# A change to a kernel

A Trainium2 kernel in raw Bass. Each change is traced through the code before it is run; then its result is given, and at the end why.

## The inputs

The reference program's inputs, by name, type and shape:

~~~text
L0_attn_x: float32 [4, 512, 128]
L0_attn_Wq: float32 [128, 128]
L0_attn_bq: float32 [128]
L0_attn_Wk: float32 [128, 128]
L0_attn_bk: float32 [128]
L0_attn_Wv: float32 [128, 256]
L0_attn_bv: float32 [256]
L0_attn_Wg: float32 [128, 256]
L0_attn_bg: float32 [256]
L0_attn_Wo: float32 [256, 128]
L0_attn_bo: float32 [128]
L0_ffn_wqkv: float32 [2, 128, 1536]
L0_ffn_q_scale: float32 [2, 64]
L0_ffn_k_scale: float32 [2, 64]
L0_ffn_wo: float32 [2, 512, 128]
L0_ffn_ln_g: float32 [2, 128]
L0_ffn_ln_b: float32 [2, 128]
L0_ffn_w1: float32 [2, 128, 682]
L0_ffn_b1: float32 [2, 682]
L0_ffn_w2: float32 [2, 341, 128]
L0_ffn_b2: float32 [2, 128]
L1_attn_Wk: float32 [128, 128]
L1_attn_Wq: float32 [128, 128]
L1_attn_Wv: float32 [128, 128]
L1_attn_Wo: float32 [128, 128]
L1_attn_bo: float32 [128]
L1_attn_kln_g: float32 [8]
L1_attn_kln_b: float32 [8]
L1_attn_qln_g: float32 [8]
L1_attn_qln_b: float32 [8]
L1_ffn_w1_w: float32 [512, 128]
L1_ffn_w1_s: float32 [512]
L1_ffn_w2_w: float32 [512, 128]
L1_ffn_w2_s: float32 [512]
L1_ffn_h1_w: float32 [512, 512]
L1_ffn_h1_s: float32 [512]
L1_ffn_h2_w: float32 [512, 512]
L1_ffn_h2_s: float32 [512]
L1_ffn_w3_w: float32 [128, 512]
L1_ffn_w3_s: float32 [128]
~~~

## The kernel

This version passes the check below. Parts that the changes do not touch are left out, as marked.

~~~python
from contextlib import ExitStack
import concourse.bass as bass
from concourse import mybir
ALU = mybir.AluOpType
ACT = mybir.ActivationFunctionType
F32 = mybir.dt.float32
F32R = mybir.dt.float32r
I32 = mybir.dt.int32
BF16 = mybir.dt.bfloat16
AX = mybir.AxisListType.X
P = 128
S = 512
NT = 4
G = 8
D = 128
H1, K1, V1 = 16, 8, 16
H2, D2, WIN = 8, 64, 64
HID = 341
KB = [128, 128, 85]
H3, D3 = 16, 8
EPS = 1e-5
def offsets(parts):
    at, out = 0, {}
# ... lines 24 to 45 left out
def build(nc, x, wts, rows, consts, out):
    with ExitStack() as ctx:
# ... lines 48 to 54 left out
        xM = sb("x_tokens", [P, G, D])
        xi = sb("x_inner", [P, G, D])
# ... lines 57 to 69 left out
        gb3 = sb("gain_bias3", [P, 512])
# ... lines 71 to 78 left out
        def w_(name):
            a, n = WEIGHTS[name]
            return W[:, a:a + n]
        def r_(name):
            a, n = ROWS[name]
            return R[:, a:a + n]
# ... lines 85 to 120 left out
        gel2 = a2["qk"][:, 0:1024].rearrange("p (i d) -> p i d", i=2)
        hh2 = a2["qk"][:, 1024:4096].rearrange("p (b k s) -> p b k s", b=2, k=3)
# ... lines 123 to 136 left out
        QS = a3["QS"].rearrange("p (g h r) -> p g h r", g=G, h=H3)
        KS = a3["KS"].rearrange("p (g h r) -> p g h r", g=G, h=H3)
        vp = a3["vp"].rearrange("p (g h r) -> p g h r", g=G, h=H3)
# ... lines 140 to 153 left out
        banks = ctx.enter_context(nc.psum_tensor("bank", [P, 8 * 512], F32))
# ... lines 155 to 164 left out
        masks_ready = sem("masks_ready")
# ... lines 166 to 169 left out
        def counter(name):
            s = sem(name)
            cleared.append(s)
            return s
# ... lines 174 to 177 left out
        pool_step = counter("pool_step")
        pe_xT, xT_ready = counter("pe_xT"), counter("xT_ready")
        var_ready, rstd_ready = counter("var_ready"), counter("rstd_ready")
        xM_ready = counter("xM_ready")
# ... lines 182 to 188 left out
        (pads_ready, pe_hT, hT_ready, pe_q, pe_k, pe_v, sq_ready, ss_ready, rn_ready, qn_ready, swapped_ready,
         rot_ready, q_rotated, q_ready, pe_qT, pe_kT, qT_ready, kk_ready, vA_ready, pe_S, shift_ready, P_ready, pe_PT,
         PT2_ready, pe_O, o_ready, pe_oT, oT_ready, pe_wo2, xa_ready, pe_hs, hs_kept, hn_ready, pe_wg, pe_wa, gel_ready,
         hh_ready, xb2_ready, pe_w2, xf_ready) = (counter(n) for n in (
# ... lines 193 to 196 left out
             "xb2_ready", "pe_w2", "xf_ready"))
        vS_landed = [counter(f"vS_landed{i}") for i in range(4)]
        (strips_blank, centred3, pe_qkv3, cen3_ready, sq3_ready, ss3_read, v3_ready, scaled3, affine3, affine_step,
         strips_ready, pe_qS, pe_kS, qS_ready, kS_ready, pe_A, mx_ready, negmax_ready, pe_qS2, qS2_ready,
         pe_B, E_ready, pe_V, oS_ready, pe_oS, oN_ready, pe_oN, oNT_ready, pe_wo3, z3_ready) = (counter(n) for n in (
             "strips_blank", "centred3", "pe_qkv3", "cen3_ready", "sq3_ready", "ss3_read", "v3_ready", "scaled3",
             "affine3", "affine_step", "strips_ready", "pe_qS", "pe_kS", "qS_ready", "kS_ready", "pe_A", "mx_ready",
             "negmax_ready", "pe_qS2", "qS2_ready", "pe_B", "E_ready", "pe_V", "oS_ready", "pe_oS", "oN_ready",
             "pe_oN", "oNT_ready", "pe_wo3", "z3_ready"))
# ... lines 206 to 211 stand in the diff
        place = {}
        last = [None] * 8
        turn = [4]
        def take(pe, key, until, bank=None):
            if bank is None:
                bank = turn[0] % 7
                turn[0] += 1
            for s, v in last[bank] or []:
                pe.wait_ge(s, v)
            last[bank] = until
            place[key] = bank
            return psum[bank]
        def held(key):
            return psum[place[key]]
# ... lines 226 to 228 left out
        def pair_end(eng, it):
            eng.drain().then_inc(arrived, 1)
# ... lines 231 to 247 left out
        K_AT = {NG * u: u + 1 for u in range(G - 1)}
        V_AT = {NG * u + LAG + 1 + i: (u, i) for u in range(G) for i in range(NG)}
# ... lines 250 to 260 stand in the diff
        END = max(HEADS_AT) + 1
        NORMED3_AT = max(FINISHED_AT) + 1
# ... lines 263 to 265 left out
        for n in range(2 * G):
            total[n % 4] += 16
            vS_count[n] = total[n % 4]
# ... lines 269 to 274 stand in the diff
                 "kv": 6, "yT": 6, "wo1": 7}
        CENTRED1 = 6
        BANK2 = {"hT": 3, "q": 0, "k": 1, "v": 2, "hs": 3, "qT": 4, "kT": 5, "oT": 3, "PT": (6, 2), "S": (4, 5),
                 "wo2": 3, "O": (6, 2)}
        def tile(t):
            return slice(1 + t * P, 1 + (t + 1) * P)
        block = ctx.enter_context(nc.Block())
        @block.tensor
        def _(pe):
            def transposes(bank, sources, n=None):
                for i, src in enumerate(sources):
                    mm = pe.transpose(bank[:, i * P:(i + 1) * P], src, ident)
                return mm
            def features(c, b, ready, count, bank=None):
                bank = take(pe, ("xT", c), [(xT_ready, c + 1)], bank=bank)
                pe.wait_ge(ready, count)
                transposes(bank, [xM[:, 4 * b + t, :] for t in range(NT)]).then_inc(pe_xT, 1)
# ... lines 292 to 295 left out
            def project_heads(g):
# ... lines 297 to 299 left out
                for k in range(2):
                    mm = pe.matmul(bank[:, 0:P], yT1[:, g % 2, k * P:(k + 1) * P],
                                   w_("wo1")[:, k * P:(k + 1) * P], start=(k == 0), stop=(k == 1))
                mm.then_inc(pe_wo1, 1)
            def retention():
# ... lines 305 to 312 left out
                def values_gates(b):
                    pe.wait_ge(centred1, CENTRED1)
                    for t in range(NT):
                        g = 4 * b + t
                        bank = take(pe, ("vg", g), [(gate_pre, g + 1)], bank=BANK1["vg"][g])
                        pe.matmul(bank[:], hT[:, b, tile(t)], w_("vg1"), start=True, stop=True).then_inc(pe_vg, 1)
# ... lines 319 to 331 left out
                def outputs(g):
# ... lines 333 to 342 left out
                    for r in range(4):
                        pe.wait_ge(PT1_ready, 4 * g + r + 1)
                        for c in range(4):
                            mm = pe.matmul(bank[32 * c:32 * c + 32, r * P:(r + 1) * P], v1[:, g, 4 * r + c, :],
# ... lines 347 to 377 left out
            def window_layer(l):
                src = xM if l == 0 else xi
                def window_features(b):
                    i = 4 * l + b
                    bank = take(pe, ("hT", i), [(hT_ready, i + 1)], bank=BANK2["hT"])
                    if l == 0:
                        pe.wait_ge(xM_ready, NT * (b + 1))
                    else:
                        pe.wait_ge(xf_ready, NT * (b + 1))
                    transposes(bank, [src[:, 4 * b + j, :] for j in range(NT)]).then_inc(pe_hT, 1)
                for s in range(G + 5):
                    def project(n, j, name, done, until):
                        b, t = divmod(n % G, NT)
                        bank = take(pe, (name, n), [until], bank=BANK2[name])
                        pe.matmul(bank[:], hT[:, b, t * P:(t + 1) * P], w_(f"qkv2_{l}")[:, 512 * j:512 * j + 512],
                                  start=True, stop=True).then_inc(done, 1)
                    g = s
                    if g < G:
                        n = G * l + g
                        b, t = divmod(g, NT)
# ... lines 398 to 400 left out
                            pe.wait_ge(hT_ready, 4 * l + b + 1)
                        project(n, 0, "q", pe_q, (swapped_ready, 2 * n + 1))
# ... lines 403 to 408 stand in the diff
                        pe.wait_ge(xa_ready, n + 1)
                        bank = take(pe, ("hs", n), [(hs_kept, n + 1)], bank=BANK2["hs"])
                        mm = pe.matmul(bank[:, 0:64], c_("shift"), xi[:, g, 64:P], start=True, stop=(g % NT == 0))
                        if g % NT:
                            mm = pe.matmul(bank[:, 0:64], c_("carry"), xi[:, g - 1, 64:P], start=False, stop=True)
                        mm.then_inc(pe_hs, 1)
# ... lines 415 to 433 left out
                    if 0 <= g < G:
# ... lines 435 to 437 left out
                        transposes(bank, [o2[:, g % 2, 2 * i:2 * i + 2, :].rearrange("p h d -> p (h d)")
                                          for i in range(4)]).then_inc(pe_oT, 1)
# ... lines 440 to 447 left out
                    if 0 <= g < G:
# ... lines 449 to 460 left out
                        for m in range(4):
                            for half in range(2):
                                rows, bank = slice(64 * half, 64 * half + 64), held(("S", n, half))
                                for w in range(2):
                                    mm = pe.matmul(bank[64 * w:64 * w + 64, m * P:(m + 1) * P],
# ... lines 466 to 468 left out
                                if m == 3:
                                    mm.then_inc(pe_S, 1)
                    g = s - 3
                    if 0 <= g < G:
# ... lines 473 to 475 left out
                        for k in range(4):
                            mm = pe.matmul(bank[:, 0:P], oT2[:, g % 2, k, :],
                                           w_(f"wo2_{l}")[:, k * P:(k + 1) * P], start=(k == 0), stop=(k == 3))
                        mm.then_inc(pe_wo2, 1)
                    g = s - 2
                    if 0 <= g < G:
# ... lines 482 to 484 left out
                        for c in range(2):
                            pe.wait_ge(PT2_ready, 2 * n + c + 1)
                            bank = take(pe, ("O", n, c), [(o_ready, 2 * n + c + 1)], bank=BANK2["O"][c])
                            for i in range(4):
                                h = 4 * c + i
                                for w, v in ((0, vS2), (1, vA2)):
                                    mm = pe.matmul(bank[64 * w:64 * w + 64, 65 * i:65 * i + 65],
                                                   PT2[:, g % 2, h, 64 * w:64 * w + 64], v[:, n % 4, h, :],
                                                   start=True, stop=True)
# ... lines 494 to 519 stand in the diff
                n = G * l + g
                b, t = divmod(g, NT)
                i = 4 * l + 2 + b
                if t == 0:
                    take(pe, ("hT", i), [(hT_ready, i + 1)], bank=7)
                pe.wait_ge(hn_ready, n + 1)
                mm = pe.transpose(held(("hT", i))[:, t * P:(t + 1) * P], hn2[:, g % 2, :], ident)
                mm.then_inc(pe_hT, 1)
            def causal():
# ... lines 529 to 534 left out
                def features3(b):
                    bank = take(pe, ("xT", 2 + b), [(xT_ready, 2 + b + 1)], bank=6)
                    pe.wait_ge(xM_ready, G + NT * (b + 1))
                    transposes(bank, [xM[:, 4 * b + t, :] for t in range(NT)]).then_inc(pe_xT, 1)
# ... lines 539 to 542 left out
                def q_strips(u):
                    pe.wait_ge(strips_ready, NT * (u // 4 + 1))
                    bank = take(pe, ("qS", u), [(qS_ready, u + 1)], bank=6)
                    transposes(bank, strip_sources(QS, u)).then_inc(pe_qS, 1)
                def k_strips(u):
                    pe.wait_ge(strips_ready, NT * (u // 4 + 1))
                    bank = take(pe, ("kS", u), [(kS_ready, u + 1)], bank=6)
                    transposes(bank, strip_sources(KS, u)).then_inc(pe_kS, 1)
                def shifted_strips(u):
                    pe.wait_ge(negmax_ready, u + 1)
                    bank = take(pe, ("qS2", u), [(qS2_ready, u + 1)], bank=6)
                    transposes(bank, strip_sources(QS, u)).then_inc(pe_qS2, 1)
# ... lines 555 to 564 left out
                def first_pass(fills):
# ... lines 566 to 577 left out
                    for f in fills:
                        u, group, p = fill_of(f)
                        for n in range(2):
                            for t, at in A_GROUPS[group]:
                                mm = masked(psum[2 * place["A", f] + n], at + t * P)
                        mm.then_inc(pe_A, 1)
                def second_pass(fills):
                    for f in fills:
# ... lines 586 to 589 left out
                        for n in range(2):
                            rows = slice(64 * p + 32 * n, 64 * p + 32 * n + 32)
                            for t, at in B_GROUPS[group]:
                                mm = pe.matmul(psum[2 * i + n][:, at:at + (NT - t) * P],
                                               kS[rows, u % 3, t * P:(t + 1) * P], qS2[rows, u % 2, t * P:S],
                                               start=(at == 0), stop=True, skip_group_check=True)
                        mm.then_inc(pe_B, 1)
                def values(u, group):
# ... lines 598 to 602 left out
                    for t, at in B_GROUPS[group]:
                        for h in range(4):
                            mm = pe.matmul(psum[7][32 * h:32 * h + 32, t * P:S], vp[:, 4 * b + t, 4 * quad + h, :],
                                           PT3[group][:, h, at:at + (NT - t) * P],
                                           start=(t == 0), stop=(t == 2), skip_group_check=True)
                    mm.then_inc(pe_V, 1)
# ... lines 609 to 612 left out
                def gather(b):
                    pe.wait_ge(oN_ready, 4 * (b + 1))
                    bank = take(pe, ("oN", b), [(oNT_ready, b + 1)], bank=6)
                    transposes(bank, [oN3[:, 4 * b + t, :, :].rearrange("p h d -> p (h d)") for t in range(NT)])\
                        .then_inc(pe_oN, 1)
                def finish(g, bank=None):
                    b, t = divmod(g, NT)
                    pe.wait_ge(oNT_ready, b + 1)
                    bank = take(pe, ("wo3", g), [(z3_ready, g + 1)], bank=bank)
# ... lines 622 to 635 stand in the diff
                        project(PROJECT_AT[s], 6)
                    if s in Q2_AT:
                        shifted_strips(Q2_AT[s])
# ... lines 639 to 662 left out
            def hidden(b, k, places=(None, None)):
                pe.wait_ge(xT_ready, 4 + b + 1)
                i = 4 * b + k
                for name, done, until, at in (("f1", pe_f1, silu_ready, places[0]), ("f2", pe_f2, h0_ready, places[1])):
                    bank = take(pe, (name, i), [(until, i + 1)], bank=at)
                    pe.matmul(bank[:], w_(name)[:, k * P:(k + 1) * P], hT[:, b, 1:S + 1],
                              start=True, stop=True).then_inc(done, 1)
            def mlp():
                def wide(name, src, have, done, until, b, ks):
                    pe.wait_ge(have, 4 * (b + 1))
                    for k in ks:
                        i = 4 * b + k
                        bank = take(pe, (name, i), [(until, i + 1)])
                        for c in range(4):
                            mm = pe.matmul(bank[:], w_(name)[:, 512 * c + k * P:512 * c + (k + 1) * P],
                                           src[:, b, c, :], start=(c == 0), stop=(c == 3))
                        mm.then_inc(done, 1)
                def narrow(b):
                    pe.wait_ge(h2_ready, 4 * (b + 1))
                    for t in range(NT):
                        g = NT * b + t
                        bank = take(pe, ("w3", g), [(z4_scaled, g + 1)])
                        for c in range(4):
                            mm = pe.matmul(bank[:, 0:P], h04[:, b, c, t * P:(t + 1) * P],
                                           w_("w3")[:, c * P:(c + 1) * P], start=(c == 0), stop=(c == 3))
                        mm.then_inc(pe_w3, 1)
# ... lines 689 to 700 left out
            with pe.Fori(0, 2) as it:
                retention()
                pe.wait_ge(consts_loaded[2], 16)
                for l in range(2):
# ... lines 705 to 712 stand in the diff
        @block.vector
        def _(dve):
            steps = [0]
            def link(ins):
                steps[0] += 1
                ins.then_inc(dve_step, 1)
                dve.wait_ge(dve_step, steps[0])
            def norm_stats(k, parts):
                for i, part in enumerate(parts):
                    link(dve.bn_stats(stats[:, 6 * i:6 * i + 6], part))
                link(dve.bn_aggr(meanvar[:, k % 4, :], stats[:, 0:6 * len(parts)]))
                dve.tensor_scalar(vareps[:, k % 4:k % 4 + 1], meanvar[:, k % 4, 1:2], EPS, None, ALU.add)\
                    .then_inc(var_ready, 1)
            def norm_apply(k, dst, src):
                dve.wait_ge(rstd_ready, k + 1)
                return dve.tensor_scalar(dst, src, meanvar[:, k % 4, 0:1], rstd[:, k % 4:k % 4 + 1],
                                         ALU.subtract, ALU.mult)
# ... lines 730 to 737 left out
            def residual(g):
                dve.wait_ge(pe_wo1, g + 1)
                dve.wait_ge(xb1_ready, 1)
                if g >= 2:
                    dve.wait_ge(xM_ready, g - 1)
# ... lines 743 to 746 left out
            def retention_normed(g):
                norm_apply(LN1 + g, xM[:, g, :], z1[:, g % 2, :]).then_inc(xM_ready, 1)
# ... lines 749 to 832 left out
            def gated_hidden(l, b, kb):
                i, K = 3 * (2 * l + b) + kb, KB[kb]
                dve.wait_ge(gel_ready, i + 1)
                dve.wait_ge(pe_wa, i + 1)
                dve.scalar_tensor_tensor(out=hh2[0:K, b, kb, :], in0=held(("wa", i))[0:K, :],
                                         scalar=w_(f"b1_{l}")[0:K, kb:kb + 1], in1=gel2[0:K, i % 2, :],
                                         op0=ALU.add, op1=ALU.mult).then_inc(hh_ready, 1)
            def window_layer(l):
# ... lines 841 to 846 left out
                def shifted_stats(g):
                    n = G * l + g
                    dve.wait_ge(pe_hs, n + 1)
# ... lines 850 to 855 left out
                def shifted_normed(g):
                    norm_apply(first + g, hn2[:, g % 2, 0:64], xi[:, g, 0:64])
                    norm_apply(first + g, hn2[:, g % 2, 64:P], hn2[:, g % 2, 64:P]).then_inc(hn_ready, 1)
                for s in range(G + 5):
# ... lines 860 to 864 left out
                    if g < G:
                        n = G * l + g
                        t = g % NT
                        if n < 3:
# ... lines 869 to 874 stand in the diff
                        dve.tensor_scalar(ss2[:, g % 2, :], ss2[:, g % 2, :], 1e-24, None, ALU.max)\
                            .then_inc(ss_ready, 1)
# ... lines 877 to 879 left out
                        for i, name in enumerate("qk"):
# ... lines 881 to 892 left out
                        if g in FIRST_TILES:
                            dve.wait_ge(swapped_ready, 2 * n + 2)
                            dve.tensor_tensor(straight2, straight2, swapped2, ALU.add).then_inc(rot_ready, 1)
# ... lines 896 to 899 left out
                            for half, done in ((1, qn_ready), (0, q_ready)):
                                at = slice(512 * half, 512 * half + 512)
                                ins = dve.tensor_tensor(qk2[:, g % 2, at].rearrange("p (h d) -> p h d", d=D2),
# ... lines 903 to 905 left out
                                ins.then_inc(done, 1)
# ... lines 907 to 924 left out
                    if 0 <= g < G:
                        n = G * l + g
                        if n >= 2:
                            dve.wait_ge(pe_oT, n - 1)
                        for c in range(2):
                            dve.wait_ge(pe_O, 2 * n + c + 1)
                            o = held(("O", n, c))[:, 0:260].rearrange("p (h d) -> p h d", h=4)
                            rs = a2["rs"][:, 4 * c:4 * c + 4].unsqueeze(2)
# ... lines 933 to 958 stand in the diff
                link(dve.tensor_reduce(a2["rn"], qk, AX, ALU.add))
                link(dve.tensor_scalar(mean, mean, 1.0 / D3, None, ALU.mult))
                dve.tensor_tensor(qk, qk, mean.to_broadcast([P, 32, D3]), ALU.subtract).then_inc(centred3, 1)
            def causal():
                def stats3(g):
                    dve.wait_ge(sq3_ready, g + 1)
                    ss = a3["ss"]
                    dve.tensor_reduce(ss, sq3[:, g % 2], AX, ALU.add).then_inc(ss3_read, 1)
                    dve.wait_ge(ss3_read, g + 1)
                    link(dve.tensor_scalar(var3[:, g % NT, :], ss, 1.0 / D3, EPS, ALU.mult, ALU.add))
                def roots():
                    v, y = a3["z"][:, 0:128], a3["rs"]
                    half, t = a3["z"][:, 128:256], a3["t"]
                    link(dve.tensor_single_scalar(y.bitcast(I32), v.bitcast(I32), 1, ALU.arith_shift_right))
                    link(dve.tensor_scalar(y.bitcast(I32), y.bitcast(I32), -1.0, float(0x5F3759DF),
                                           ALU.mult, ALU.add))
                    link(dve.tensor_scalar(half, v, -0.5, None, ALU.mult))
                    for _ in range(3):
                        link(dve.tensor_tensor(t, y, y, ALU.mult))
                        link(dve.tensor_tensor(t, t, half, ALU.mult))
                        link(dve.scalar_tensor_tensor(out=y, in0=t, scalar=1.5, in1=y, op0=ALU.add, op1=ALU.mult))
                def scale(g):
# ... lines 981 to 987 stand in the diff
                    else:
                        ins.then_inc(scaled3, 1)
                def low(g):
                    dve.wait_ge(hi_placed, g + 1)
                    n = cen3[:, g % NT]
                    if g == 0:
                        dve.wait_ge(strips_blank, 2)
                    dve.tensor_tensor(QS[:, g, :, 16:24], n[:, 0:16, :], QS[:, g, :, 0:8], ALU.subtract)
                    dve.tensor_tensor(KS[:, g, :, 8:16], n[:, 16:32, :], KS[:, g, :, 0:8], ALU.subtract)\
                        .then_inc(strips_ready, 1)
                def maxima(f):
# ... lines 999 to 1001 left out
                    for t, at in A_GROUPS[group]:
                        ins = dve.tensor_reduce(mx3[:, u % 2, t, 2 * p:2 * p + 2], scores[:, :, at:at + (t + 1) * P],
                                                AX, ALU.max)
                    ins.then_inc(mx_ready, 1)
# ... lines 1006 to 1025 left out
                def finish(g):
                    dve.wait_ge(pe_wo3, g + 1)
                    dve.wait_ge(xb3_ready, 1)
                    if g >= 2:
                        dve.wait_ge(xM_ready, 2 * G + g - 1)
                    dve.tensor_tensor(z3[:, g % 2, :], held(("wo3", g))[:, 0:P], xi[:, g, :], ALU.add)\
                        .then_inc(z3_ready, 1)
                    dve.wait_ge(z3_ready, g + 1)
                    norm_stats(LN3 + g, [z3[:, g % 2, :]])
                    if g % NT:
                        norm_apply(LN3 + g - 1, xM[:, g - 1, :], z3[:, (g - 1) % 2, :]).then_inc(xM_ready, 1)
# ... lines 1037 to 1046 stand in the diff
                        if f % NF == NF - 1:
                            negated(f // NF)
                    if s in STATS_AT:
                        stats3(STATS_AT[s])
                        if STATS_AT[s] == G - 1:
                            roots()
                    for g in SCALE_AT.get(s, ()):
                        scale(g)
# ... lines 1055 to 1058 left out
                    if s == NORMED3_AT:
                        norm_apply(LN3 + NT - 1, xM[:, NT - 1, :], z3[:, (NT - 1) % 2, :]).then_inc(xM_ready, 1)
# ... lines 1061 to 1067 left out
                norm_apply(LN3 + G - 1, xM[:, G - 1, :], z3[:, (G - 1) % 2, :]).then_inc(xM_ready, 1)
# ... lines 1069 to 1075 left out
            def mlp():
                for i in range(4, 8):
                    hidden(i)
                for g in range(G):
# ... lines 1080 to 1087 left out
                    if g >= 1:
                        norm_apply(LN4 + g - 1, xi[:, g - 1, :], z4[:, (g - 1) % 2, :]).then_inc(out_ready, 1)
                norm_apply(LN4 + G - 1, xi[:, G - 1, :], z4[:, (G - 1) % 2, :]).then_inc(out_ready, 1)
            def centre_values():
                dve.wait_ge(loaded[0], 16)
                dve.wait_ge(rows_loaded[0], 16)
                done = 0
# ... lines 1095 to 1118 left out
        def _(act):
# ... lines 1120 to 1129 left out
            def retention():
# ... lines 1131 to 1138 left out
                def expand(b):
                    act.wait_ge(qkT_ready, 4 if b else 1)
                    act.wait_ge(consts_loaded[1], 16)
                    for c in range(4):
                        ins = act.activation(qx1[b][:, c, :], qT1[:, b, :], ACT.Copy, scale=c_("headmask")[:, c:c + 1])
# ... lines 1144 to 1160 left out
            def window_layer(l):
# ... lines 1162 to 1166 left out
                for s in range(G + 3):
# ... lines 1168 to 1190 left out
                    if 0 <= g < G:
# ... lines 1192 to 1196 left out
                        ins = evac(kk2[:, g % 2, :, 64:192], src)
                        if g % NT < NT - 1:
                            ins = evac(kk2[:, (g + 1) % 2, :, 0:64], src[:, :, 64:P])
                        ins.then_inc(kk_ready, 1)
# ... lines 1201 to 1205 left out
                    if 0 <= g < G:
                        n = G * l + g
                        act.wait_ge(pe_oT, n + 1)
# ... lines 1209 to 1212 left out
                    if 0 <= g < G:
                        n = G * l + g
                        if n >= 2:
                            act.wait_ge(pe_O, 2 * (n - 1))
# ... lines 1217 to 1221 left out
                    if 0 <= g < G:
# ... lines 1223 to 1225 left out
                        for c in range(2):
                            act.wait_ge(shift_ready, 2 * n + c + 1)
                            for m in range(4):
                                h = 2 * m + c
# ... lines 1230 to 1251 stand in the diff
                    bank = held(("qkv3", g))
                    if g >= NT:
# ... lines 1254 to 1257 left out
                    act.activation(sq3[:, g % 2].rearrange("p h d -> p (h d)"), bank[:, 0:256], ACT.Square)\
                        .then_inc(sq3_ready, 1)
# ... lines 1260 to 1266 stand in the diff
                    evac(KS[:, g, :, 0:8].bitcast(F32R), n[:, 16:32, :])
                    evac(KS[:, g, :, 16:24].bitcast(F32R), n[:, 16:32, :]).then_inc(hi_placed, 1)
# ... lines 1269 to 1300 left out
                act.wait_ge(strips_blank, 2)
                for g in range(NT):
                    projected(g)
                for g in range(NT):
                    place_high(g)
# ... lines 1306 to 1312 stand in the diff
                    for g in HIGH_AT.get(s, ()):
                        place_high(g)
# ... lines 1315 to 1333 left out
            def hidden(i):
# ... lines 1335 to 1337 left out
                act.activation(silu4[:, i % 2, :], held(("f1", i))[:], ACT.Silu,
                               scale=w_("s4")[:, i % 4:i % 4 + 1]).then_inc(silu_ready, 1)
            def mlp():
                def wide(name, dst, done, ready, at, b, ks):
                    for k in ks:
                        i = 4 * b + k
                        act.wait_ge(done, i + 1)
                        act.activation(dst[:, b, k, :], held((name, i))[:], ACT.Gelu,
                                       scale=w_("s4")[:, at + k:at + k + 1]).then_inc(ready, 1)
# ... lines 1347 to 1368 left out
        def _(pool):
            def root(k):
                pool.wait_ge(var_ready, k + 1)
                pool.tensor_tensor(rstd[:, k % 4:k % 4 + 1], vareps[:, k % 4:k % 4 + 1], neghalf[:], ALU.pow)\
                    .then_inc(rstd_ready, 1)
            def tables():
# ... lines 1375 to 1382 left out
                for l in range(2):
                    gains = r_(f"qs{l}").rearrange("p (k d) -> p k d", k=4)
                    for k in range(4):
                        ins = pool.tensor_tensor(table2[:, l, k % 2, :, k // 2, :], rot2[:, k, :, :],
                                                gains[:, k:k + 1, :].to_broadcast([P, NT, D2]), ALU.mult)
                ins.then_inc(tables_ready, 1)
            def retention():
                pool.memset(v1[:, :, :, V1 + 1:32], 0.0)
                pool.memset(state[:, :, :, V1 + 1:32], 0.0)
                pool.drain().then_inc(pads1_ready, 1)
                for b in range(2):
                    pool.wait_ge(x_first[b], 16)
                for b in range(2):
# ... lines 1396 to 1398 left out
                    for side, dst in ((0, qT1), (1, kT1)):
                        pool.wait_ge(qk1_scaled, 4 * b + 2 * side + 2)
                        pool.tensor_tensor(dst[:, b, :], scaled1[:, 2 * side, :], scaled1[:, 2 * side + 1, :],
                                           ALU.add).then_inc(qkT_ready, 1)
                tables()
                for s in range(G):
# ... lines 1405 to 1407 left out
                    if g < G:
# ... lines 1409 to 1416 left out
                        pool.tensor_tensor(grstd1[:, g % 2, :], gvar1[:, g % 2, :],
                                           neghalf[:].to_broadcast([P, H1]), ALU.pow).then_inc(grstd_ready, 1)
                    if s >= 3 and s - 3 < G:
                        root(LN1 + s - 3)
            def pads():
# ... lines 1422 to 1424 left out
                pool.drain().then_inc(settle, 1)
                pool.memset(vS2[:, :, :, D2:D2 + 1], 1.0)
                pool.memset(vA2[:, :, :, D2:D2 + 1], 1.0)
                pool.drain().then_inc(pads_ready, 1)
            def window_layer(l):
                for s in range(G + 4):
                    if l == 0 and s < 3:
# ... lines 1432 to 1437 stand in the diff
                        pool.wait_ge(ss_ready, n + 1)
                        pool.tensor_tensor(rn2[:, g % 2, :], ss2[:, g % 2, :], neghalf[:].to_broadcast([P, 16]),
                                           ALU.pow).then_inc(rn_ready, 1)
                        if g not in FIRST_TILES:
                            pool.wait_ge(rn_ready, n + 1)
                            for half, rotated, done, seen in ((1, rot_ready, qn_ready, pe_kT),
                                                              (0, q_rotated, q_ready, pe_qT)):
                                at = slice(512 * half, 512 * half + 512)
                                pool.wait_ge(swapped_ready, 2 * n + 1 + half)
                                pool.tensor_tensor(straight2[:, at], straight2[:, at], swapped2[:, at], ALU.add)\
                                    .then_inc(rotated, 1)
                                pool.wait_ge(rotated, n + 1)
                                if n >= 2:
                                    pool.wait_ge(seen, n - 1)
                                pool.tensor_tensor(qk2[:, g % 2, at].rearrange("p (h d) -> p h d", d=D2),
# ... lines 1453 to 1487 stand in the diff
                    for t, at in B_GROUPS[group]:
                        diagonal = PT3[group][:, 2 * p:2 * p + 2, at:at + P]
# ... lines 1490 to 1495 stand in the diff
                    for f in fills_b(s):
                        keep(f)
                    if s in FINISHED_AT:
                        root(LN3 + FINISHED_AT[s])
                for g in range(NT, G):
                    root(LN3 + g)
            pool.wait_ge(masks_loaded, 16)
            pool.tensor_copy(later_bf[:],
                             arena[:, STAGING:STAGING + MASKS_WIDTH]).then_inc(masks_ready, 1)
# ... lines 1505 to 1516 left out
        def _(sp):
            sp.dma_start(C[:, 0:CONST_CUTS[1]], consts[:, 0:CONST_CUTS[1]]).then_inc(consts_loaded[0], 16)
            for b in range(2):
                sp.dma_start(xM[:, 4 * b:4 * b + 4, :], x[b].rearrange("(t p) d -> p t d", p=P)).then_inc(x_first[b], 16)
# ... lines 1521 to 1625 left out
    half = np.arange(0, D2, 2, dtype=f32)
# ... lines 1627 to 1630 left out
    scale = base[None, :].astype(np.float64) ** ((pos - S // 2) / float(WIN // 2))[:, None]
    scale = np.concatenate([scale, scale], 1)
# ... lines 1633 to 1654 left out
~~~

## The check

Each version is built for the chip and then run in the instruction-level simulator with its race detector on. The run must end, and the outputs must be finite and agree with the reference within bounds. A version can fail by a data race, a semaphore race, a deadlock, NaN or inf, wrong values, a read of memory that it has not written, or a refusal by the build. The simulator fills memory that was never written with NaN and refuses most reads of bytes that still belong to an earlier tile.

## Change 1, to the kernel above

~~~diff
--- before.py
+++ after.py
@@ -206,6 +206,7 @@
         xb3_ready = counter("xb3_ready")
         hi_placed = counter("hi_placed")
         kept3 = counter("kept3")
+        shifted3 = counter("shifted3")
         (pe_f1, pe_f2, silu_ready, h0_ready, pe_h1, h1_ready, pe_h2, h2_ready, pe_w3, z4_scaled, out_ready) = (
             counter(n) for n in ("pe_f1", "pe_f2", "silu_ready", "h0_ready", "pe_h1", "h1_ready", "pe_h2",
                                  "h2_ready", "pe_w3", "z4_scaled", "out_ready"))
@@ -250,11 +251,12 @@
         OUT_AT = {NG * u + LAG + NG: u for u in range(G)}
         HEADS_AT = {NG * u + LAG + NG + 1: u for u in range(G)}
         WEIGHTED_AT = HEADS_AT
-        PROJECT_AT = {0: 4, 1: 5, 2: 6, 3: 7}
-        STATS_AT = {1: 4, 2: 5, 3: 6, 4: 7}
-        SCALE_AT = {5: (4, 5), 6: (6, 7)}
-        HIGH_AT = {6: (4, 5), 7: (6, 7)}
-        LOW_AT = {7: (4, 5), 8: (6, 7)}
+        FEATURES3_AT = 1
+        PROJECT_AT = {1: 4, 2: 5, 3: 6, 4: 7}
+        STATS_AT = {2: 4, 3: 5, 4: 6, 5: 7}
+        SCALE_AT = {6: (4, 5), 7: (6, 7)}
+        HIGH_AT = {7: (4, 5), 8: (6, 7)}
+        LOW_AT = {8: (4, 5), 9: (6, 7)}
         GATHER_AT = NG * 3 + LAG + NG + 2
         FINISH_AT = {GATHER_AT + 1 + g: g for g in range(NT)}
         FINISHED_AT = {s + 1: g for s, g in FINISH_AT.items()}
@@ -269,6 +271,10 @@
             if n % NT < NT - 1:
                 total[(n + 1) % 4] += 16
         FIRST_TILES = (0,)
+        WIDEN = ((0, 1), (4, 5), (0, 1))
+        NARROW = {(0, 0): (6, 2, 3, 6), (0, 1): (4, 5, 6, 7), (1, 0): (6, 2, 3, 6), (1, 1): (7, 7, 7, 7)}
+        def side_by_side(l, b):
+            return len(set(NARROW[l, b])) == 1
         SECOND_AT = (3, 0)
         LN1, LN2, LN3, LN4 = 0, 8, 32, 40
         BANK1 = {"xT": (4, 5), "qk1": (0, 1, 2, 3), "vg": (4, 5, 6, 7, 5, 6, 7, 4), "kM": (4, 5), "oT1": 4, "o1": 5,
@@ -403,6 +409,8 @@
                         project(n, 1, "k", pe_k, (swapped_ready, 2 * n + 2))
                         if n < 2:
                             gathered(G - 2 + n)
+                        if n == G:
+                            narrowed(0, 1)
                     g = s - 4
                     if 0 <= g < G:
                         n = G * l + g
@@ -494,26 +502,29 @@
                             mm.then_inc(pe_O, 1)
                     if s >= 5:
                         normed(l, s - 5)
-                    if s >= G + 2:
-                        widen(l, 0, s - G - 2)
+                    if G < s < G + 4:
+                        widen(l, 0, s - G - 1)
             def gelu_layer(l):
+                narrowed(l, 0)
                 for kb in range(3):
                     widen(l, 1, kb)
-                for g in range(G):
-                    n = G * l + g
-                    b, t = divmod(g, NT)
-                    if t == 0:
-                        pe.wait_ge(hh_ready, 3 * (2 * l + b) + 3)
-                    bank = take(pe, ("w2", n), [(xf_ready, n + 1)])
+            def narrowed(l, b):
+                pe.wait_ge(hh_ready, 3 * (2 * l + b) + 3)
+                for t in range(NT):
+                    n = G * l + NT * b + t
+                    at = t * P if side_by_side(l, b) else 0
+                    if t == 0 or not side_by_side(l, b):
+                        bank = take(pe, ("w2", n), [(xf_ready, n + NT if side_by_side(l, b) else n + 1)],
+                                    bank=NARROW[l, b][t])
                     for kb, K in enumerate(KB):
-                        mm = pe.matmul(bank[:, 0:P], hh2[0:K, b, kb, t * P:(t + 1) * P],
+                        mm = pe.matmul(bank[:, at:at + P], hh2[0:K, b, kb, t * P:(t + 1) * P],
                                        w_(f"w2_{l}")[0:K, kb * P:(kb + 1) * P], start=(kb == 0), stop=(kb == 2))
                     mm.then_inc(pe_w2, 1)
             def widen(l, b, kb):
                 i, K = 3 * (2 * l + b) + kb, KB[kb]
                 pe.wait_ge(hT_ready, 4 * l + 2 + b + 1)
-                for name, at, done, until in (("wg", HID, pe_wg, gel_ready), ("wa", 0, pe_wa, hh_ready)):
-                    bank = take(pe, (name, i), [(until, i + 1)])
+                for j, (name, at, done, until) in enumerate((("wg", HID, pe_wg, gel_ready), ("wa", 0, pe_wa, hh_ready))):
+                    bank = take(pe, (name, i), [(until, i + 1)], bank=WIDEN[kb][j])
                     pe.matmul(bank[0:K, :], w_(f"w1_{l}")[:, at + kb * P:at + kb * P + K],
                               hT[:, b, 1:S + 1], start=True, stop=True).then_inc(done, 1)
             def normed(l, g):
@@ -622,14 +633,17 @@
                     pe.matmul(bank[:, 0:P], hT[:, b, tile(t)], w_("wo3"), start=True, stop=True).then_inc(pe_wo3, 1)
                 pe.wait_ge(centred3, 1)
                 features3(0)
+                pe.wait_ge(strips_blank, 2)
+                pe.wait_ge(masks_ready, 1)
                 pe.wait_ge(xT_ready, 3)
                 for g in range(NT):
                     project(g, g)
+                narrowed(1, 1)
                 q_strips(0)
                 k_strips(0)
                 for s in range(END):
                     first_pass(fills_a(s))
-                    if s == 0:
+                    if s == FEATURES3_AT:
                         features3(1)
                     if s in PROJECT_AT:
                         pe.wait_ge(xT_ready, 4)
@@ -705,8 +719,6 @@
                     pe.wait_ge(loaded[2 + l], 16)
                     window_layer(l)
                     gelu_layer(l)
-                pe.wait_ge(strips_blank, 2)
-                pe.wait_ge(masks_ready, 1)
                 causal()
                 mlp()
                 pair_end(pe, it)
@@ -869,6 +881,8 @@
                             residual(G - 3 + n)
                         if n < 4:
                             retention_normed(G - 4 + n)
+                        if n == G:
+                            fed_forward(0, 1)
                         dve.wait_ge(sq_ready, 2 * n + 2)
                         link(dve.tensor_reduce(ss2[:, g % 2, :], sq2.rearrange("p (h d) -> p h d", d=D2),
                                                AX, ALU.add))
@@ -933,26 +947,34 @@
                             link(dve.reciprocal(rs, o[:, :, D2:D2 + 1]))
                             dve.tensor_tensor(o2[:, g % 2, 4 * c:4 * c + 4, :], o[:, :, 0:D2],
                                               rs.to_broadcast([P, 4, D2]), ALU.mult).then_inc(o_ready, 1)
-                    if s >= G + 3:
-                        gated_hidden(l, 0, s - G - 3)
+                    if s >= G + 2:
+                        gated_hidden(l, 0, s - G - 2)
             def gelu_layer(l):
-                gated_hidden(l, 0, 2)
-                for kb in range(3):
+                fed_forward(l, 0)
+                gated_hidden(l, 1, 0)
+                if l == 1:
+                    fed_normed(NT - 1)
+                for kb in range(1, 3):
                     gated_hidden(l, 1, kb)
-                last_norm = LN2 + 2 * G
-                dve.wait_ge(xb2_ready, l + 1)
-                for g in range(G):
+            def fed_normed(g):
+                norm_apply(LN2 + 2 * G + g, xM[:, g, :], xi[:, g, :]).then_inc(xM_ready, 1)
+            def fed_forward(l, b):
+                dve.wait_ge(xb2_ready, 2 * l + b + 1)
+                for t in range(NT):
+                    g = NT * b + t
                     n = G * l + g
-                    dve.wait_ge(pe_w2, n + 1)
-                    dve.tensor_tensor(xi[:, g, :], held(("w2", n))[:, 0:P], xi[:, g, :], ALU.add)\
-                        .then_inc(xf_ready, 1)
+                    if side_by_side(l, b):
+                        dve.wait_ge(pe_w2, G * l + NT * (b + 1))
+                        fed = held(("w2", G * l + NT * b))[:, t * P:(t + 1) * P]
+                    else:
+                        dve.wait_ge(pe_w2, n + 1)
+                        fed = held(("w2", n))[:, 0:P]
+                    dve.tensor_tensor(xi[:, g, :], fed, xi[:, g, :], ALU.add).then_inc(xf_ready, 1)
                     if l == 1:
                         dve.wait_ge(xf_ready, n + 1)
-                        norm_stats(last_norm + g, [xi[:, g, :]])
-                        if g >= 1:
-                            norm_apply(last_norm + g - 1, xM[:, g - 1, :], xi[:, g - 1, :]).then_inc(xM_ready, 1)
-                if l == 1:
-                    norm_apply(last_norm + G - 1, xM[:, G - 1, :], xi[:, G - 1, :]).then_inc(xM_ready, 1)
+                        norm_stats(LN2 + 2 * G + g, [xi[:, g, :]])
+                        if t:
+                            fed_normed(g - 1)
             def centre_weights():
                 qk = w_("qkv3")[:, 0:256].rearrange("p (h d) -> p h d", h=32)
                 mean = a2["rn"].unsqueeze(2)
@@ -981,7 +1003,7 @@
                     dve.wait_ge(cen3_ready, g + 1)
                     n, flat = cen3[:, g % NT], cen3[:, g % NT].rearrange("p h d -> p (h d)")
                     ins = dve.tensor_tensor(n, n, rs3[:, g % NT, :].unsqueeze(2).to_broadcast([P, 32, D3]), ALU.mult)
-                    if g < NT:
+                    if g < 2:
                         link(ins)
                         link(dve.tensor_tensor(flat, flat, gb3[:, 0:256], ALU.mult))
                         dve.tensor_tensor(flat, flat, gb3[:, 256:512], ALU.add).then_inc(affine3, 1)
@@ -1037,10 +1059,12 @@
                 for g in range(NT):
                     stats3(g)
                 roots()
-                for g in range(NT):
+                for g in (2, 3, 0, 1):
                     scale(g)
                 for g in range(NT):
                     low(g)
+                fed_forward(1, 1)
+                fed_normed(G - 1)
                 for s in range(END):
                     for f in fills_a(s):
                         maxima(f)
@@ -1230,22 +1254,25 @@
                                 ins = act.activation(sm2[:, g % 2, h, :], held(("S", n, c))[:, m * P:(m + 1) * P],
                                                      ACT.Exp, bias=a2["nb"][:, 4 * c + m:4 * c + m + 1], scale=1.0)
                             ins.then_inc(P_ready, 1)
+                    if s > G:
+                        gelu(l, 0, s - G - 1)
             def normed_features(l, b):
                 i = 4 * l + 2 + b
                 act.wait_ge(pe_hT, (2 + G) * l + 2 + NT * (b + 1))
                 act.activation(hT[:, b, 1:S + 1], held(("hT", i))[:], ACT.Identity,
                                bias=w_(f"ln2_{l}")[:, 1:2], scale=w_(f"ln2_{l}")[:, 0:1]).then_inc(hT_ready, 1)
+            def gelu(l, b, kb):
+                i, K = 3 * (2 * l + b) + kb, KB[kb]
+                act.wait_ge(pe_wg, i + 1)
+                if i >= 2:
+                    act.wait_ge(hh_ready, i - 1)
+                act.activation(gel2[0:K, i % 2, :], held(("wg", i))[0:K, :], ACT.Gelu,
+                               bias=w_(f"b1_{l}")[0:K, 3 + kb:4 + kb], scale=1.0).then_inc(gel_ready, 1)
             def gelu_layer(l):
-                for b in range(2):
-                    for kb, K in enumerate(KB):
-                        if (b, kb) == (0, 2):
-                            normed_features(l, 1)
-                        i = 3 * (2 * l + b) + kb
-                        act.wait_ge(pe_wg, i + 1)
-                        if i >= 2:
-                            act.wait_ge(hh_ready, i - 1)
-                        act.activation(gel2[0:K, i % 2, :], held(("wg", i))[0:K, :], ACT.Gelu,
-                                       bias=w_(f"b1_{l}")[0:K, 3 + kb:4 + kb], scale=1.0).then_inc(gel_ready, 1)
+                gelu(l, 0, 2)
+                normed_features(l, 1)
+                for kb in range(3):
+                    gelu(l, 1, kb)
             def causal():
                 def projected(g):
                     act.wait_ge(pe_qkv3, g + 1)
@@ -1260,7 +1287,10 @@
                     evac(vp[:, g, :, 0:D3], bank[:, 256:384].rearrange("p (h d) -> p h d", h=H3))\
                         .then_inc(v3_ready, 1)
                 def place_high(g):
-                    act.wait_ge(affine3, g + 1)
+                    if g < 2:
+                        act.wait_ge(affine3, g + 1)
+                    else:
+                        act.wait_ge(shifted3, g - 1)
                     n = cen3[:, g % NT]
                     evac(QS[:, g, :, 0:8].bitcast(F32R), n[:, 0:16, :])
                     evac(QS[:, g, :, 8:16].bitcast(F32R), n[:, 0:16, :])
@@ -1306,7 +1336,7 @@
                 q_strips(0)
                 k_strips(0)
                 for s in range(END):
-                    if s == 0:
+                    if s == FEATURES3_AT:
                         features(3, 1)
                     if s in PROJECT_AT:
                         projected(PROJECT_AT[s])
@@ -1432,6 +1462,12 @@
                         root(LN1 + G - 3 + s)
                     if s >= 4:
                         root(LN2 + G * l + s - 4)
+                    if s == G + 1:
+                        half_biased(l, 0)
+                        if l == 1:
+                            blank_keys_queries()
+                    if l == 1 and s == G + 2:
+                        blank_values()
                     g = s
                     if g < G:
                         n = G * l + g
@@ -1453,35 +1489,41 @@
                                                    straight2[:, at].rearrange("p (h d) -> p h d", d=D2),
                                                    rn2[:, g % 2, H2 * half:H2 * half + H2].unsqueeze(2)
                                                    .to_broadcast([P, H2, D2]), ALU.mult).then_inc(done, 1)
-            def gelu_layer(l):
+            def half_biased(l, b):
+                half = slice(NT * b, NT * b + NT)
                 pool.wait_ge(rows_loaded[1], 16)
-                pool.wait_ge(pe_hs, G * (l + 1))
-                pool.wait_ge(hn_ready, G * (l + 1))
-                ins = pool.tensor_tensor(xi[:], xi[:], r_(f"b2_{l}").unsqueeze(1).to_broadcast([P, G, D]), ALU.add)
+                pool.wait_ge(pe_hs, G * l + NT * (b + 1))
+                pool.wait_ge(hn_ready, G * l + NT * (b + 1))
+                ins = pool.tensor_tensor(xi[:, half, :], xi[:, half, :],
+                                         r_(f"b2_{l}").unsqueeze(1).to_broadcast([P, NT, D]), ALU.add)
                 if l == 0:
                     ins.then_inc(xb2_ready, 1)
                 else:
                     ins.then_inc(pool_step, 1)
-                    pool.wait_ge(pool_step, 1)
-                    pool.tensor_tensor(xi[:], xi[:], xM[:], ALU.add).then_inc(xb2_ready, 1)
-                    pool.memset(QS[:, :, :, 24:32], 0.0)
-                    pool.memset(KS[:, :, :, 24:26], 1.0)
-                    pool.memset(KS[:, :, :, 26:32], 0.0)
-                    pool.memset(vp[:, :, :, D3:D3 + 1], 1.0)
-                    pool.memset(vp[:, :, :, D3 + 1:32], 0.0)
-                    pool.drain().then_inc(strips_blank, 2)
-                    for g in range(G):
+                    pool.wait_ge(pool_step, b + 1)
+                    pool.tensor_tensor(xi[:, half, :], xi[:, half, :], xM[:, half, :], ALU.add).then_inc(xb2_ready, 1)
+            def blank_keys_queries():
+                pool.wait_ge(pe_O, 4 * G)
+                pool.memset(QS[:, :, :, 24:32], 0.0)
+                pool.memset(KS[:, :, :, 24:26], 1.0)
+                pool.memset(KS[:, :, :, 26:32], 0.0)
+            def blank_values():
+                pool.wait_ge(pe_oT, 2 * G)
+                pool.memset(vp[:, :, :, D3:D3 + 1], 1.0)
+                pool.memset(vp[:, :, :, D3 + 1:32], 0.0)
+                pool.drain().then_inc(strips_blank, 2)
+            def gelu_layer(l):
+                if l == 1:
+                    for g in range(NT):
                         root(LN2 + 2 * G + g)
+                half_biased(l, 1)
             def causal():
-                pool.wait_ge(xM_ready, 2 * G)
-                pool.tensor_tensor(xi[:], xM[:], r_("bo3").unsqueeze(1).to_broadcast([P, G, D]), ALU.add)\
-                    .then_inc(xb3_ready, 1)
                 def affine(g):
-                    pool.wait_ge(scaled3, g - NT + 1)
+                    pool.wait_ge(scaled3, g - 1)
                     flat = cen3[:, g % NT].rearrange("p h d -> p (h d)")
                     pool.tensor_tensor(flat, flat, gb3[:, 0:256], ALU.mult).then_inc(affine_step, 1)
-                    pool.wait_ge(affine_step, g - NT + 1)
-                    pool.tensor_tensor(flat, flat, gb3[:, 256:512], ALU.add).then_inc(affine3, 1)
+                    pool.wait_ge(affine_step, g - 1)
+                    pool.tensor_tensor(flat, flat, gb3[:, 256:512], ALU.add).then_inc(shifted3, 1)
                 def keep(f):
                     u, group, p = fill_of(f)
                     pool.wait_ge(E_ready, f + 1)
@@ -1490,6 +1532,13 @@
                         ins = pool.affine_select(out=diagonal, in_=diagonal, pattern=[[0, 2], [1, P]],
                                                  compare_op=ALU.is_ge, fill=0.0, base=0, channel_multiplier=-1)
                     ins.then_inc(kept3, 1)
+                for g in (2, 3):
+                    affine(g)
+                for g in range(NT, G):
+                    root(LN2 + 2 * G + g)
+                pool.wait_ge(xM_ready, 2 * G)
+                pool.tensor_tensor(xi[:], xM[:], r_("bo3").unsqueeze(1).to_broadcast([P, G, D]), ALU.add)\
+                    .then_inc(xb3_ready, 1)
                 for s in range(END):
                     for g in SCALE_AT.get(s, ()):
                         affine(g)
~~~

### Trace

1. Diff, hunk by hunk.
- `shifted3`: new counter.
- Causal stage maps move one step later; `FEATURES3_AT = 1`.
- `WIDEN`, `NARROW`, `side_by_side`: fixed PSUM banks.
- PE: `narrowed(0, 1)` runs at `n == G`; widening runs at s = 9..11; `gelu_layer` is split into `narrowed(l, b)`; `narrowed(1, 1)` moves into `causal`; the `strips_blank` and `masks_ready` waits move.
- DVE: `fed_forward(l, b)`, `fed_normed`, gated hidden one stage earlier, scale order (2, 3, 0, 1).
- ACT: `gelu` split; `place_high` waits on `affine3` or `shifted3`.
- Pool: `half_biased`, two blanking functions, affine for g = 2..7, later `xb3`.

2. `xb2_ready` counts. `half_biased(l, b)` adds one each: (0,0) gives 1, (0,1) 2, (1,0) 3, (1,1) 4. DVE waits `2 * l + b + 1`, the same values. For l = 1, `pool_step` is awaited at 1 then 2. The values agree.

3. Does `half_biased(l, 0)` change `xi` tiles 0..3 while the shift matmul still reads them? It waits `pe_hs` and `hn_ready` at 8l+4. Tile 4 has `g % NT == 0`, so it takes no carry from tile 3. No later reader of tiles 0..3 remains in that layer.

4. `xf_ready` and `pe_w2` order: (0,0) reaches 4, (0,1) 8, (1,0) 12, (1,1) 16. PE calls `narrowed` in that order and DVE calls `fed_forward` in that order. In bank tuple (6, 2, 3, 6) the fourth tile waits for `xf_ready` 8l+1, which DVE raises after tile 0 without needing the fourth. No cycle.

5. Bank 7 side by side: four groups at columns 0, 128, 256, 384, each finished before the next starts. The Trainium skill's PSUM page says `first_mm` clears bits of the bank, not data, so finished sums survive. DVE waits `pe_w2` 16 before its first read, so PE is not writing the bank during the read. `values` writes `psum[7]` later; PE has by then passed `features3(1)` at s = 1, which waits `xM_ready` 16, raised after all those DVE reads.

6. Does layer 1 overwrite `hh2` block 1 before `narrowed(0, 1)` reads it? `hh2` and `gel2` live in `a2["qk"]`. At n = 8, PE projects q and k, then narrows. DVE runs `fed_forward(0, 1)`, with waits to `pe_w2` 8, before its loop `for i, name in enumerate("qk")`. Pool's sums follow `swapped_ready`, which the projections' evacuation raises. The full body of that loop is left out, but Pool cannot read PSUM, and the `qk2` writes shown on DVE and Pool come after it. On the printed lines the new read precedes the rewrite.

7. Could PE block at `narrowed(0, 1)`? It waits `hh_ready` 6, from DVE's layer-0 `gated_hidden(l, 1, 2)`, which precedes layer 1. Banks 4..7 are released by counters from finished layer-0 work. `window_features(0)` needs `xf_ready` 4, already raised. `window_features(1)` needs 8 and must follow `narrowed(0, 1)`; its call is left out.

8. The tail, s = 9..12. PE widens kb 0 at 9; ACT `gelu` at its s = 9; DVE gates at 10. kb 1: PE 10, ACT 10, DVE 11. kb 2: PE 11 on banks 0 and 1, waiting `gel_ready` and `hh_ready` of kb 0, done by DVE at 10; ACT in `gelu_layer`; DVE 12. ACT's kb 2 waits `hh_ready` i-1, also kb 0. At PE s = 9, `normed(l, 4)` already needed the first feature evacuation through bank 7, before `widen`. ACT's call of `normed_features(l, 0)` is left out. No cycle in the printed order.

9. `gel2` written from s = 9: ACT waits `pe_wg`, issued after PE's transposes of the last `qk2`, which themselves waited for the sums. The old contents are spent.

10. Blanking. `blank_keys_queries` waits `pe_O` 32 (2 per tile, 16 tiles); `blank_values` waits `pe_oT` 16. PE issues O for tile 15 at s = 9. Pool performs root 5 first at its s = 9, and roots 6 and 7 are needed only by later tiles. The arena layout is left out. The old code blanked QS, KS and vp without waiting for `hh_ready` or `pe_w2`; the new waits are earlier than `hn_ready` 16, so overlap with late window buffers cannot be settled here. `strips_blank` still guards ACT and `low(0)`.

11. Do ACT's causal writes reach `hh2` while `narrowed(1, 1)` reads it? `project(0..3)` now precedes that read, so `cen3`, `sq3` and DVE's `a3["z"]` and `a3["rs"]` are written unordered with it. Whether these share bytes with `a2["qk"]` is left out. This remains an open exposure, not a finding.

12. Normalisation slots. `LN2 + 2 * G` is 24, so indices 24..27 then 28..31 follow 16..23 in both DVE and Pool. Index 28 reuses slot 0 after `fed_normed(0)` on DVE. Pool issues roots 24..27 in `gelu_layer`, then `half_biased(1, 1)`, then affines 2 and 3, then 28..31. DVE scales 2, 3 before `fed_forward(1, 1)`, so Pool is not held by a later DVE act.

13. Affine counts. `scaled3` is raised for g = 2, 3, 4.. as 1, 2, 3..; Pool waits g-1: 1, 2, 3, up to 6 for g = 7. `shifted3` matches; ACT waits g-1 for g ≥ 2. `affine3` serves only g = 0, 1 with values 1, 2. The reorder (2, 3, 0, 1) agrees, and `cen3_ready` g+1 only makes early scales wait.

14. `xM` and `xi`: `fed_normed(0..3)` write xM tiles already read by `half_biased(1, 0)`, ordered by `xb2_ready` 3; tiles 4..7 by 4. Pool's `xb3` write of `xi` waits `xM_ready` 16, after the last norm's read. PE `features3(0)` needs 12, reached by `fed_normed(3)` in `gelu_layer`. Correct totals.

15. Stage shift. `features3(1)` and ACT's `features(3, 1)` both sit at s = 1, then project at 1..4, stats 2..5, scale 6, 7, high 7, 8, low 8, 9. `k_strips(4)` falls at 3·NG; three score groups give s = 9. PE runs `first_pass` at s = 9 before it, so DVE can finish maxima and then `low(6)`, `low(7)`; `strips_ready` 8 arrives. Margin is thin but closed if NG is 3, which is left out.

16. Weighing: the counters, banks and norm slots all match, and no printed line shows a fault. The riskiest new access is `narrowed(0, 1)` reading `hh2` inside layer 1, closed by `dve.wait_ge(pe_w2, n + 1)` ahead of the tile's DVE work. The residual risk is a data race through the unseen arena layout (steps 10, 11). The forecast is a pass.

Verdict before the run: it passes the check (chance of passing: 69 in 100).

### Result

The version passed the check. It also gave the right result on a Trainium2 chip.

## Why change 1 passed

A near version failed with a data race:

~~~text
PsumBankConflict: PSUM bank conflict (core 0): DVE READ(bank) and the earlier PE WRITE(bank) both use PSUM bank 6, partitions 0-31, and nothing orders them: the earlier instruction is PE instruction #822 and engine DVE is only synchronized with PE instructions through #813.
Prior Instruction I-1300 :  PE Matmult out=[dt.float32@bank_set+3456:[[4096, 128], [1, 128]]] in=[dt.float32@weights_set+4270:[[13688, 85], [1, 128]], dt.float32@arena_set+6528:[[23000, 85], [1, 128]]] start_tensor_calc=False stop_tensor_calc=True tile_size=(128, 128) tile_position=(0, 0)  update:S[pe_w2]++1
[cut]
~~~

From that version to this one:

~~~diff
--- before.py
+++ after.py
@@ -273,5 +273,7 @@
         FIRST_TILES = (0,)
         WIDEN = ((0, 1), (4, 5), (0, 1))
-        NARROW = (6, 7)
+        NARROW = {(0, 0): (6, 2, 3, 6), (0, 1): (4, 5, 6, 7), (1, 0): (6, 2, 3, 6), (1, 1): (7, 7, 7, 7)}
+        def side_by_side(l, b):
+            return len(set(NARROW[l, b])) == 1
         SECOND_AT = (3, 0)
         LN1, LN2, LN3, LN4 = 0, 8, 32, 40
@@ -508,9 +510,13 @@
                     widen(l, 1, kb)
             def narrowed(l, b):
-                bank = take(pe, ("w2", l, b), [(xf_ready, G * l + NT * (b + 1))], bank=NARROW[b])
                 pe.wait_ge(hh_ready, 3 * (2 * l + b) + 3)
                 for t in range(NT):
+                    n = G * l + NT * b + t
+                    at = t * P if side_by_side(l, b) else 0
+                    if t == 0 or not side_by_side(l, b):
+                        bank = take(pe, ("w2", n), [(xf_ready, n + NT if side_by_side(l, b) else n + 1)],
+                                    bank=NARROW[l, b][t])
                     for kb, K in enumerate(KB):
-                        mm = pe.matmul(bank[:, t * P:(t + 1) * P], hh2[0:K, b, kb, t * P:(t + 1) * P],
+                        mm = pe.matmul(bank[:, at:at + P], hh2[0:K, b, kb, t * P:(t + 1) * P],
                                        w_(f"w2_{l}")[0:K, kb * P:(kb + 1) * P], start=(kb == 0), stop=(kb == 2))
                     mm.then_inc(pe_w2, 1)
@@ -958,7 +964,11 @@
                     g = NT * b + t
                     n = G * l + g
-                    dve.wait_ge(pe_w2, n + 1)
-                    dve.tensor_tensor(xi[:, g, :], held(("w2", l, b))[:, t * P:(t + 1) * P], xi[:, g, :], ALU.add)\
-                        .then_inc(xf_ready, 1)
+                    if side_by_side(l, b):
+                        dve.wait_ge(pe_w2, G * l + NT * (b + 1))
+                        fed = held(("w2", G * l + NT * b))[:, t * P:(t + 1) * P]
+                    else:
+                        dve.wait_ge(pe_w2, n + 1)
+                        fed = held(("w2", n))[:, 0:P]
+                    dve.tensor_tensor(xi[:, g, :], fed, xi[:, g, :], ALU.add).then_inc(xf_ready, 1)
                     if l == 1:
                         dve.wait_ge(xf_ready, n + 1)
~~~

Most easily broken is the feed-forward sum, where the DVE drains tiles while PE still writes later ones. The PSUM skill page decides it: two engines on one bank and quadrant collide even at disjoint columns; the message applies the same rule.

The near version's `NARROW = (6, 7)` put four tiles side by side in one bank, yet the DVE began after `dve.wait_ge(pe_w2, n + 1)`. The reported write starts at 3456 = 6·512 + 384, so it is tile 3 of bank 6. Its number, 822, is nine past 813: three tiles of three matmuls. The reader is therefore likely the DVE sum of tile 0.

Now `(6, 2, 3, 6)` and `(4, 5, 6, 7)` keep consecutive tiles in separate banks. The repeated bank 6 is safe because `take` stores `(xf_ready, n + 1)` for tile 0 and waits for it before tile 3. Only `(7, 7, 7, 7)` stays side by side. There `dve.wait_ge(pe_w2, G * l + NT * (b + 1))` is 16, all four tiles, before the first read. PE's tile loop there holds no wait on the DVE's sums, so this wait cannot close a cycle within it.

The trace in hindsight. The forecast was right. Step 5 decided half of it: the wait for `pe_w2` 16 keeps PE out of bank 7 during the reads. Step 4 took bank 6's wait on `xf_ready` 8l+1 only as a cycle question, so the separate banks were never credited with preventing a collision.

Step 3 is false in "No later reader of tiles 0..3 remains in that layer": `fed_forward(l, 0)` reads `xi[:, g, :]` for g = 0..3, ordered by `xb2_ready` 2l+1.

Steps 6, 7, 8, 9, 10, 11 and 15 leaned on left-out calls, layout or `NG`. The simulator's pass settles those doubts for its schedules and race detector; the chip's right result is a separate observation.

To carry over. When several matmul outputs share a PSUM bank and quadrant and another engine drains them one by one, check that its reads are ordered against all the writes there, for example that its first read waits for the last write to that bank, or that each output has its own bank with reuse gated on the earlier read.
